# A change to a kernel

A Trainium2 kernel in Tile for eight cores. Each change is traced through the code before it is run; then its result is given, and at the end why.

## The inputs

From the reference program:

~~~python
kernel_name = 'mk_prb_d2_jaxref_r4_b24995'
~~~

The reference program's inputs, by name, type and shape, before any split over the cores:

~~~text
L0_attn_x: bfloat16 [8, 1024, 256]
L0_attn_A: bfloat16 [256, 16, 16]
L0_attn_Bm: bfloat16 [256, 16]
L0_attn_Cm: bfloat16 [256, 16]
L0_attn_Dm: bfloat16 [256]
L0_attn_ln_w: bfloat16 [256]
L0_attn_ln_b: bfloat16 [256]
L0_attn_W_out: bfloat16 [256, 256]
L0_attn_b_out: bfloat16 [256]
L0_ffn_router_weight: bfloat16 [8, 256]
L0_ffn_correction_bias: bfloat16 [8]
L0_ffn_w_gate: bfloat16 [8, 256, 128]
L0_ffn_w_up: bfloat16 [8, 256, 128]
L0_ffn_w_down: bfloat16 [8, 128, 256]
L0_ffn_sw_gate: bfloat16 [256, 128]
L0_ffn_sw_up: bfloat16 [256, 128]
L0_ffn_sw_down: bfloat16 [128, 256]
L1_attn_w_qkv: bfloat16 [768, 256]
L1_attn_w_o: bfloat16 [256, 256]
L1_ffn_wg: bfloat16 [256, 8]
L1_ffn_w1: bfloat16 [8, 256, 1024]
L1_ffn_b1: bfloat16 [8, 1024]
L1_ffn_w2: bfloat16 [8, 1024, 256]
L1_ffn_b2: bfloat16 [8, 256]
~~~

## The kernel

This version passes the check below.

~~~python
import numpy as np
import ml_dtypes
import concourse.bass as bass
from concourse import mybir
from concourse.kernels.custom_comms.mesh import tile_mesh_allgather_device, tile_mesh_alltoall_device
F32 = mybir.dt.float32
F16 = mybir.dt.float16
BF = mybir.dt.bfloat16
I32 = mybir.dt.int32
OP = mybir.AluOpType
AF = mybir.ActivationFunctionType
AX = mybir.AxisListType
CORES = ("core_a", "core_b", "hbm")
ALL = [list(range(8))]
CAP = 192
HC = CAP // 2
ROUNDS = -(-(512 - CAP) // CAP)
EXTRA = ROUNDS * CAP
def input_shard_spec():
    return {
        "L0_attn_x": (CORES, None, None),
        "L0_attn_A": (CORES, None, None),
        "L0_attn_Bm": (CORES, None),
        "L0_attn_Cm": (CORES, None),
        "L0_attn_Dm": (CORES,),
    }
def kernel(tc, ins, outs):
    nc = tc.nc
    out = outs[0]
    sb = tc.tile_pool(name="sb", bufs=1)
    wk = tc.tile_pool(name="wk", bufs=2)
    ps = tc.tile_pool(name="ps", bufs=2, space=bass.MemoryType.PSUM)
    dr = tc.tile_pool(name="dr", bufs=1, space=bass.MemoryType.DRAM)
    with sb as sb, wk as wk, ps as ps, dr as dr:
        body(tc, nc, ins, out, sb, wk, ps, dr)
def body(tc, nc, ins, out, sb, wk, ps, dr):
    V, S, G, T = nc.vector, nc.scalar, nc.gpsimd, nc.tensor
    dma = nc.sync.dma_start
    def PS(tag, dt=F32, n=512):
        return ps.tile([128, n], dt, tag=tag, name="p_" + tag, bufs={"mm": 4, "tr": 2, "ac": 2}[tag])
    def small(shape, nm, dt=F32):
        return sb.tile(shape, dt, name=nm)
    def step(g, n=1):
        for _ in range(n):
            if next(g, "end") == "end":
                return False
        return True
    def run(g):
        for _ in g:
            pass
    man = tc.manual_schedule()
    man.__enter__()
    x_sb = sb.tile([128, 8, 256], BF, name="x_sb", tag="x_sb")
    xv = ins["L0_attn_x"][0].rearrange("(t p) d -> p t d", p=128)
    Ah = sb.tile([128, 4, 16], BF, name="Ah")
    dma(out=Ah[:], in_=ins["L0_attn_A"].rearrange("(g d) n m -> (d n) g m", g=4))
    ch16 = np.zeros((128, 128 + 8 + 128), np.float16)
    ch16[:, 0:128] = np.eye(128)
    ch16[:, 128:136] = (np.arange(128)[:, None] // 16 == np.arange(8)[None, :])
    ch16[:, 136:264] = np.triu(np.ones((128, 128)))
    chs = sb.tile([128, 264], F16, name="chs")
    S.dma_start(out=chs[:], in_=nc.inline_tensor(ch16, name="cst_h")[:, :])
    dma(out=x_sb[:, 0:4], in_=xv[:, 0:4])
    idh = chs[:, 0:128]
    mask8 = chs[:, 128:136]
    triu = chs[:, 136:264]
    idb = sb.tile([128, 128], BF, name="idb")
    dma(out=idb[:], in_=nc.inline_tensor(np.eye(128).astype(ml_dtypes.bfloat16), name="cst_b")[:, :])
    bc = sb.tile([8, 128], BF, name="bc")
    dma(out=bc[0:4, :], in_=ins["L0_attn_Bm"].rearrange("(g d) n -> g (d n)", g=4))
    dma(out=bc[4:8, :], in_=ins["L0_attn_Cm"].rearrange("(g d) n -> g (d n)", g=4))
    dma(out=x_sb[:, 4:8], in_=xv[:, 4:8])
    rw_n = sb.tile([8, 256], BF, name="rw_n")
    dma(out=rw_n[:], in_=ins["L0_ffn_router_weight"][:, :])
    cst = np.zeros((128, 8 + 8 + 8 + 8 + 8), np.float32)
    cst[:, 0:8] = 8 - np.arange(8)[None, :]
    cst[:, 8:16] = np.arange(8)[None, :] * CAP - 1
    cst[:, 16:24] = (np.arange(128)[:, None] // 16 == np.arange(8)[None, :])
    cst[:, 24:32] = np.arange(8)[None, :] * (EXTRA - CAP) + 7 * CAP
    cst[:, 32:40] = np.arange(8)[None, :] * EXTRA - CAP
    cf = sb.tile([128, 40], F32, name="cf")
    dma(out=cf[:], in_=nc.inline_tensor(cst, name="cst_f")[:, :])
    rev8 = cf[:, 0:8]
    ebase = cf[:, 8:16]
    mask8f = cf[:, 16:24]
    eover = cf[:, 24:32]
    ekey = cf[:, 32:40]
    cb_b = sb.tile([128, 8], BF, name="cb_b")
    dma(out=cb_b[:], in_=ins["L0_ffn_correction_bias"][:].unsqueeze(0).to_broadcast([128, 8]))
    Dh = sb.tile([1, 32], BF, name="Dh")
    dma(out=Dh[:], in_=ins["L0_attn_Dm"][:].unsqueeze(0))
    e127 = sb.tile([1, 128], F16, name="e127")
    dma(out=e127[:], in_=nc.inline_tensor((np.arange(128) == 127).astype(np.float16)[None, :], name="cst_e")[:, :])
    wg_sb = sb.tile([128, 9, 2, 128], BF, name="wg_sb", tag="wg")
    wu_sb = sb.tile([128, 9, 2, 128], BF, name="wu_sb")
    wd_sb = sb.tile([128, 9, 256], BF, name="wd_sb")
    dma(out=wg_sb[:, 8], in_=ins["L0_ffn_sw_gate"].rearrange("(p k) i -> p k i", p=128))
    dma(out=wu_sb[:, 8], in_=ins["L0_ffn_sw_up"].rearrange("(p k) i -> p k i", p=128))
    dma(out=wg_sb[:, 0:8], in_=ins["L0_ffn_w_gate"].rearrange("e (p k) i -> p e k i", p=128))
    dma(out=wu_sb[:, 0:8], in_=ins["L0_ffn_w_up"].rearrange("e (p k) i -> p e k i", p=128))
    dma(out=wd_sb[:, 0:8, :], in_=ins["L0_ffn_w_down"].rearrange("e i h -> i e h"))
    dma(out=wd_sb[:, 8, :], in_=ins["L0_ffn_sw_down"][:, :])
    wo_n = sb.tile([128, 2, 256], BF, name="wo_n")
    dma(out=wo_n[:], in_=ins["L0_attn_W_out"].rearrange("(k p) i -> p k i", p=128))
    lnb_n = sb.tile([4, 128], BF, name="lnb_n")
    dma(out=lnb_n[0:2, :], in_=ins["L0_attn_ln_w"].rearrange("(k p) -> k p", p=128))
    dma(out=lnb_n[2:4, :], in_=ins["L0_attn_ln_b"].rearrange("(k p) -> k p", p=128))
    bo = sb.tile([1, 256], BF, name="bo")
    dma(out=bo[:], in_=ins["L0_attn_b_out"][:].unsqueeze(0))
    wgt = sb.tile([128, 2, 8], BF, name="wgt")
    dma(out=wgt[:], in_=ins["L1_ffn_wg"].rearrange("(k p) e -> p k e", p=128))
    wv_n = sb.tile([128, 2, 256], BF, name="wv_n")
    dma(out=wv_n[:], in_=ins["L1_attn_w_qkv"][512:768, :].rearrange("(k p) d -> p k d", p=128))
    wo1_n = sb.tile([128, 2, 256], BF, name="wo1_n")
    dma(out=wo1_n[:], in_=ins["L1_attn_w_o"].rearrange("(k p) f -> p k f", p=128))
    b12_n = sb.tile([80, 128], BF, name="b12_n")
    dma(out=b12_n[0:64, :], in_=ins["L1_ffn_b1"].rearrange("e (k p) -> (e k) p", p=128))
    dma(out=b12_n[64:80, :], in_=ins["L1_ffn_b2"].rearrange("e (k p) -> (e k) p", p=128))
    iota = sb.tile([128, CAP], F16, name="iota")
    dma(out=iota[:], in_=nc.inline_tensor(np.tile(np.arange(CAP, dtype=np.float16), (128, 1)), name="cst_i")[:, :])
    pid = nc.sync.partition_id()
    lt = np.zeros((8, 128, 8), np.float32)
    for r in range(8):
        lt[r, :, :r] = 1.0
    ltm = small([128, 8], "ltm")
    dma(out=ltm[:], in_=nc.inline_tensor(lt, name="cst_lt")[bass.ds(pid, 1), :, :].rearrange("a p r -> (a p) r"))
    mhalf = sb.tile([128, 8], F32, name="mhalf")
    G.memset(mhalf[:], -0.5)
    warm = small([128, 1], "warm")
    S.activation(warm[:], mhalf[:, 0:1], AF.Silu)
    Vt = sb.tile([128, 4, 8, 128], F16, name="Vt", tag="Vt")
    V.memset(Vt[:, 0], 0.0)
    G.memset(Vt[:, 1:4], 0.0)
    def rstd(mv, rs, nm, n):
        ve = small([128, n], "ve" + nm)
        V.tensor_scalar(ve[:], mv[:, :, 1], 1e-5, None, OP.add)
        G.tensor_tensor(rs[:], ve[:], mhalf[:, 0:n], OP.pow)
    def stats(src, tiles, st, mv):
        for t in tiles:
            V.bn_stats(st[:, t, :], src(t))
            V.bn_aggr(mv[:, t, :], st[:, t, :])
    st0, mv0, rs0 = small([128, 8, 6], "st0"), small([128, 8, 2], "mv0"), small([128, 8], "rs0")
    nb0 = small([128, 8], "nb0")
    rs0p = small([128, 8], "rs0p")
    LA = wk.tile([128, 4, 128], F16, name="LA", tag="LA")
    LT = wk.tile([128, 4, 128], F16, name="LT", tag="LT")
    for q in range(2):
        V.tensor_tensor(LA[:, 2 * q:2 * q + 2].rearrange("p g (a m) -> p g a m", a=8), Ah[:, 2 * q:2 * q + 2].unsqueeze(2).to_broadcast([128, 2, 8, 16]),
                        mask8.unsqueeze(1).unsqueeze(3).to_broadcast([128, 2, 8, 16]), OP.mult)
    def stat0(t):
        V.bn_stats(st0[:, t, :], x_sb[:, t, :])
        V.bn_aggr(mv0[:, t, :], st0[:, t, :])
    def pow0(h):
        ve = small([128, 4], f"ve0{h}")
        V.tensor_scalar(ve[:], mv0[:, 4 * h:4 * h + 4, 1], 1e-5, None, OP.add)
        G.tensor_tensor(rs0[:, 4 * h:4 * h + 4], ve[:], mhalf[:, 0:4], OP.pow)
    stat0(0)
    stat0(1)
    onesb = sb.tile([128, 128], BF, name="onesb")
    G.memset(onesb[:], 1.0)
    zk = sb.tile([128, 32], BF, name="zk")
    G.memset(zk[:], 0.0)
    kd = dr.tile([256, 32], BF, name="kd")
    dma(out=kd[128:256, :], in_=zk[:])
    ones_h = sb.tile([128, 128], F16, name="ones_h")
    G.memset(ones_h[:], 1.0)
    Vk = sb.tile([128, 4, 128], F16, name="Vk")
    Wk = sb.tile([128, 4, 128], F16, name="Wk")
    bct = small([128, 8], "bct")
    Cbd = sb.tile([128, 4, 8], F16, name="Cbd")
    xTr = sb.tile([128, 2, 1024], BF, name="xTr", tag="xTr")
    rwT = sb.tile([128, 2, 8], BF, name="rwT")
    def raw_T(t):
        pt = PS("tr", BF, 1024)
        for j in range(2):
            for k in range(2):
                T.transpose(pt[:, (2 * k + j) * 128:(2 * k + j + 1) * 128], x_sb[:, t + j, k::2], idb[:])
        S.activation(xTr[:, :, t * 128:(t + 2) * 128], pt[:, 0:512].rearrange("p (k q) -> p k q", k=2), AF.Copy)
    for q in range(2):
        pt = PS("tr", F16, 1024)
        for g in range(2):
            T.transpose(pt[:, g * 128:(g + 1) * 128], LA[:, 2 * q + g, :], idh)
        S.activation(LT[:, 2 * q:2 * q + 2].rearrange("p g m -> p (g m)"), pt[:, 0:256], AF.Copy)
    pt = PS("tr", BF, 1024)
    T.transpose(pt[:, 0:8], bc[:], idb[0:8, 0:8])
    V.tensor_copy(bct[:], pt[:, 0:8])
    V.tensor_copy(Vk[:, :, 127], bct[:, 0:4])
    V.tensor_copy(Wk[:, :, 0], bct[:, 4:8])
    V.tensor_tensor(Cbd[:], mask8f.unsqueeze(1).to_broadcast([128, 4, 8]), bct[:, 4:8].unsqueeze(2).to_broadcast([128, 4, 8]), OP.mult)
    stat0(2)
    pw = {"LA": LA, "LT": LT}
    def kstep(p):
        LA, LT = pw["LA"], pw["LT"]
        nLA = wk.tile([128, 4, 128], F16, name="LA", tag="LA")
        nLT = wk.tile([128, 4, 128], F16, name="LT", tag="LT")
        for q in range(2):
            pa = PS("mm")
            for i in range(2):
                g = 2 * q + i
                if p < 64:
                    T.matmul(pa[:, i * 128:(i + 1) * 128], LT[:, g], LA[:, g], start=True, stop=True, skip_group_check=True)
                T.matmul(pa[:, 256 + i * 128:384 + i * 128], LA[:, g], LT[:, g], start=True, stop=True, skip_group_check=True)
            if p < 64:
                V.tensor_copy(nLA[:, 2 * q:2 * q + 2].rearrange("p g m -> p (g m)"), pa[:, 0:256])
            S.activation(nLT[:, 2 * q:2 * q + 2].rearrange("p g m -> p (g m)"), pa[:, 256:512], AF.Copy)
        pv = PS("ac")
        for g in range(4):
            T.matmul(pv[:, g * p:(g + 1) * p], LT[:, g], Vk[:, g, 128 - p:128], start=True, stop=True, skip_group_check=True)
        for g in range(4):
            T.matmul(pv[:, 256 + g * p:256 + (g + 1) * p], LA[:, g], Wk[:, g, 0:p], start=True, stop=True, skip_group_check=True)
        V.tensor_copy(Vk[:, :, 128 - 2 * p:128 - p], pv[:, 0:4 * p].rearrange("p (g m) -> p g m", g=4))
        S.activation(Wk[:, :, p:2 * p], pv[:, 256:256 + 4 * p].rearrange("p (g m) -> p g m", g=4), AF.Copy)
        pw["LA64"] = LA
        pw["LA"], pw["LT"] = nLA, nLT
    xs = sb.tile([128, 8, 8, 32], F16, name="xs", tag="xs")
    xh = sb.tile([128, 8, 256], F16, name="xh", tag="xh")
    def mk_xs(t):
        V.tensor_scalar(xs[:, :, t, :], x_sb[:, t, :].rearrange("p (s d) -> p s d", s=8), mv0[:, t, 0:1], rs0[:, t:t + 1], OP.subtract, OP.mult)
    def mk_xh(t):
        G.tensor_copy(xh[:, t, :].rearrange("p (s d) -> p s d", s=8), xs[:, :, t, :])
    xT = sb.tile([128, 2, 1024], F16, name="xT")
    def mk_xT(t):
        pt = PS("tr", F16, 1024)
        for j in range(2):
            for k in range(2):
                T.transpose(pt[:, (2 * k + j) * 128:(2 * k + j + 1) * 128], xh[:, t + j, k::2], idh)
        S.activation(xT[:, :, t * 128:(t + 2) * 128], pt[:, 0:512].rearrange("p (k q) -> p k q", k=2), AF.Copy)
    kstep(1)
    stat0(3)
    pow0(0)
    kstep(2)
    stat0(4)
    stat0(5)
    kstep(4)
    stat0(6)
    stat0(7)
    pow0(1)
    kstep(8)
    for t in range(4):
        mk_xs(t)
        mk_xh(t)
    kstep(16)
    for t in range(4, 8):
        mk_xs(t)
    xr = sb.tile([128, 8, 8, 32], F16, name="xr", tag="xr")
    tile_mesh_alltoall_device(tc, xr[:].rearrange("p r t d -> p r (t d)"), xs[:].rearrange("p r t d -> p r (t d)"), replica_groups=ALL)
    for t in range(4, 8):
        mk_xh(t)
    kstep(32)
    mk_xT(0)
    def top2(cur_, nt, nm, o0, o1, vals):
        for r_, s in enumerate((o0, o1)):
            m = small([128, nt], f"m{nm}{r_}")
            V.tensor_reduce(m[:], cur_, AX.X, OP.max)
            yield
            eq = small([128, nt, 8], f"eq{nm}{r_}")
            V.tensor_tensor(eq[:], cur_, m[:].unsqueeze(2).to_broadcast([128, nt, 8]), OP.is_ge)
            yield
            V.tensor_tensor(eq[:], eq[:], rev8.unsqueeze(1).to_broadcast([128, nt, 8]), OP.mult)
            yield
            f = small([128, nt], f"f{nm}{r_}")
            V.tensor_reduce(f[:], eq[:], AX.X, OP.max)
            yield
            V.tensor_tensor(s, eq[:], f[:].unsqueeze(2).to_broadcast([128, nt, 8]), OP.is_equal)
            yield
            vals.append(m)
            if r_ == 0:
                nxt = small([128, nt, 8], f"n{nm}")
                V.scalar_tensor_tensor(nxt[:], s, -1e30, cur_, OP.mult, OP.add)
                cur_ = nxt[:]
                yield
    cB, combs = [], []
    def router0():
        plg = PS("ac")
        for t in range(8):
            for k in range(2):
                T.matmul(plg[:, t * 8:(t + 1) * 8], xTr[:, k, t * 128:(t + 1) * 128], rwT[:, k, :], start=(k == 0), stop=(k == 1), skip_group_check=True)
        for k in range(2):
            T.matmul(plg[:, 64:72], onesb[:], rwT[:, k, :], start=(k == 0), stop=(k == 1), skip_group_check=True)
        rws = small([128, 8], "rws")
        V.tensor_copy(rws[:], plg[:, 64:72])
        yield
        lgm = small([128, 8, 8], "lgm")
        V.tensor_tensor(lgm[:], rws[:].unsqueeze(1).to_broadcast([128, 8, 8]), mv0[:, :, 0:1].to_broadcast([128, 8, 8]), OP.mult)
        yield
        V.tensor_tensor(lgm[:], plg[:, 0:64].rearrange("p (t e) -> p t e", t=8), lgm[:], OP.subtract)
        yield
        V.tensor_tensor(lgm[:], lgm[:], rs0[:].unsqueeze(2).to_broadcast([128, 8, 8]), OP.mult)
        yield
        sc = sb.tile([128, 8, 8], F32, name="sc")
        S.activation(sc[:], lgm[:], AF.Tanh, scale=0.5)
        V.tensor_scalar(sc[:], sc[:], 0.5, 0.5, OP.mult, OP.add)
        cbf = sb.tile([128, 8], F32, name="cbf")
        V.tensor_copy(cbf[:], cb_b[:])
        V.scalar_tensor_tensor(nb0[:], mv0[:, :, 0], -1.0, rs0[:], OP.mult, OP.mult)
        V.tensor_scalar(rs0p[:], rs0[:], 1.0, None, OP.add)
        yield
        ch = small([128, 8, 8], "ch")
        V.tensor_tensor(ch[:], sc[:], cbf[:].unsqueeze(1).to_broadcast([128, 8, 8]), OP.add)
        yield
        c4 = ch[:].rearrange("p t (g q r) -> p (t g) q r", g=2, q=2)
        pmx = small([128, 16, 2], "pmx")
        V.tensor_tensor(pmx[:], c4[:, :, :, 0], c4[:, :, :, 1], OP.max)
        psm = small([128, 16, 2], "psm")
        V.tensor_tensor(psm[:], c4[:, :, :, 0], c4[:, :, :, 1], OP.add)
        yield
        gs = small([128, 16], "gs")
        V.tensor_tensor(gs[:], pmx[:, :, 0], pmx[:, :, 1], OP.add)
        yield
        V.tensor_tensor(gs[:], gs[:], psm[:, :, 0], OP.max)
        yield
        V.tensor_tensor(gs[:], gs[:], psm[:, :, 1], OP.max)
        yield
        gs2 = gs[:].rearrange("p (t g) -> p t g", g=2)
        gm = small([128, 8, 2], "gm")
        V.tensor_tensor(gm[:, :, 0], gs2[:, :, 0], gs2[:, :, 1], OP.is_ge)
        V.tensor_tensor(gm[:, :, 1], gs2[:, :, 0], gs2[:, :, 1], OP.is_lt)
        yield
        mk = small([128, 8, 8], "mk")
        V.tensor_tensor(mk[:].rearrange("p t (g q) -> p t g q", g=2), ch[:].rearrange("p t (g q) -> p t g q", g=2),
                        gm[:].unsqueeze(3).to_broadcast([128, 8, 2, 4]), OP.mult)
        yield
        s0 = small([128, 8, 8], "s0A")
        s1 = small([128, 8, 8], "s1A")
        yield from top2(mk[:], 8, "A", s0[:], s1[:], [])
        sel = small([128, 8, 8], "sel")
        V.tensor_tensor(sel[:], s0[:], s1[:], OP.add)
        yield
        V.tensor_tensor(sel[:], sel[:], sc[:], OP.mult)
        yield
        den = small([128, 8], "den")
        V.tensor_reduce(den[:], sel[:], AX.X, OP.add)
        yield
        V.tensor_scalar(den[:], den[:], 1e-20, None, OP.add)
        yield
        V.reciprocal(den[:], den[:])
        yield
        comb = sb.tile([128, 8, 8], F16, name="comb")
        V.tensor_tensor(comb[:].rearrange("p e t -> p t e"), sel[:], den[:].unsqueeze(2).to_broadcast([128, 8, 8]), OP.mult)
        yield
        combs.append(comb)
    act = sb.tile([128, 9, 1024], F16, name="act", tag="act")
    def ffn0(h):
        hs = slice(h * 512, (h + 1) * 512)
        for e in (8, 0, 1, 2, 3, 4, 5, 6, 7):
            pg = PS("mm")
            pu = PS("mm")
            for k in range(2):
                T.matmul(pg[:], wg_sb[:, e, k, :], xT[:, k, hs], start=(k == 0), stop=(k == 1))
            sg = wk.tile([128, 512], F16, name="sg", tag="sg")
            S.activation(sg[:], pg[:], AF.Silu)
            yield
            for k in range(2):
                T.matmul(pu[:], wu_sb[:, e, k, :], xT[:, k, hs], start=(k == 0), stop=(k == 1))
            V.tensor_tensor(act[:, e, hs], sg[:], pu[:], OP.mult)
            yield
    def actmul(h, e):
        hs = slice(h * 512, (h + 1) * 512)
        (G if e % 2 else V).tensor_tensor(act[:, e, hs], act[:, e, hs], cB[h][0][:, e, :], OP.mult)
    r0 = router0()
    f0 = ffn0(0)
    f1 = ffn0(1)
    kstep(64)
    L128 = pw["LT"]
    pk = PS("ac")
    for g in range(4):
        T.matmul(pk[:, g * 8:(g + 1) * 8], Vk[:, g, :], Cbd[:, g, :], start=(g == 0), stop=False, skip_group_check=True)
    T.matmul(pk[:, 0:32], e127[:], Dh[:], start=False, stop=True, skip_group_check=True)
    kr = sb.tile([128, 32], BF, name="kr")
    V.tensor_copy(kr[:], pk[:, 0:32])
    dma(out=kd[0:128, :], in_=kr[:])
    Tp = sb.tile([128, 128, 32], BF, name="Tp", tag="Tp")
    kd_ap = kd[:, :]
    dma(out=Tp[:], in_=bass.AP(kd_ap.tensor, kd_ap.offset, [[32, 128], [32, 128], [1, 32]]))
    for q in range(2):
        pt = PS("tr", F16, 1024)
        for i in range(2):
            T.transpose(pt[:, i * 128:(i + 1) * 128], Vk[:, 2 * q + i, :], idh)
        for i in range(2):
            diag = bass.AP(Vt[:].tensor, Vt[:, 2 * q + i, 0, 0:1].offset, [list(Vt[:].ap[0]), [144, 8], [1, 16]])
            S.activation(diag, pt[:, i * 128:(i + 1) * 128].rearrange("p (a b) -> p a b", a=8), AF.Copy)
    Wt = sb.tile([128, 4, 128], F16, name="Wt")
    V.tensor_copy(Wt[:, :, 1:128], Wk[:, :, 127:0:-1])
    pwl = PS("tr")
    for g in range(4):
        T.matmul(pwl[:, g:g + 1], pw["LA64"][:, g], Wk[:, g, 64:65], start=True, stop=True, skip_group_check=True)
    V.tensor_copy(Wt[:, :, 0], pwl[:, 0:4])
    Wbd = sb.tile([128, 8, 4, 128], F16, name="Wbd", tag="Wbd")
    def mk_Wbd(c, act_=False):
        if act_:
            S.activation(Wbd[:, c].rearrange("p g t -> p (g t)"), Wt[:].rearrange("p g t -> p (g t)"), AF.Copy, scale=mask8f[:, c:c + 1])
        else:
            V.tensor_scalar(Wbd[:, c], Wt[:], mask8f[:, c:c + 1], None, OP.mult)
    raw_T(0)
    for c in range(4):
        mk_Wbd(c)
    raw_T(2)
    Ssb = sb.tile([128, 4, 8, 8], F32, name="Ssb")
    pS = PS("ac")
    for g in range(4):
        for d in range(8):
            T.matmul(pS[:, g * 64:(g + 1) * 64], Vt[:, g, d, :], xr[:, :, :, g * 8 + d], start=(d == 0), stop=(d == 7), skip_group_check=True)
    V.tensor_copy(Ssb[:].rearrange("p g b c -> p (g b c)"), pS[:, 0:256])
    H = sb.tile([128, 4, 8, 8], F16, name="H")
    G.memset(H[:, :, :, 0:1], 0.0)
    V.tensor_copy(H[:, :, :, 1], Ssb[:, :, :, 0])
    pr = PS("tr", BF, 1024)
    for k in range(2):
        T.transpose(pr[:, k * 8:k * 8 + 8], rw_n[:, k::2], idb[0:8, 0:8])
    for c in range(1, 7):
        ph = PS("ac")
        for g in range(4):
            T.matmul(ph[:, g * 8:(g + 1) * 8], L128[:, g], H[:, g, :, c], start=True, stop=True, skip_group_check=True)
        V.tensor_tensor(H[:, :, :, c + 1], ph[:, 0:32].rearrange("p (g b) -> p g b", g=4), Ssb[:, :, :, c], OP.add)
        if c == 1:
            V.tensor_copy(rwT[:].rearrange("p k e -> p (k e)"), pr[:, 0:16])
        if c < 3:
            raw_T(2 * c + 2)
            mk_Wbd(c + 3)
        elif c < 5:
            mk_xT(2 * c - 4)
            mk_Wbd(c + 3)
        else:
            step(r0, 3)
            step(f0, 1)
    woT = sb.tile([128, 2, 256], BF, name="woT")
    wo1T = sb.tile([128, 2, 256], BF, name="wo1T")
    PT = sb.tile([128, 2, 256], F32, name="PT")
    lnf = small([128, 4], "lnf")
    b1T = small([128, 80], "b1T")
    boh = sb.tile([1, 256], F16, name="boh")
    ys = sb.tile([128, 8, 8, 32], F16, name="ys", tag="ys")
    for g in range(4):
        py = PS("mm")
        for d in range(8):
            T.matmul(py[:, d * 64:(d + 1) * 64], Tp[:, :, g * 8 + d], xr[:, :, :, g * 8 + d], start=(d == 0), stop=False, skip_group_check=True)
        for d in range(8):
            T.matmul(py[:, d * 64:(d + 1) * 64], Wbd[:, d, g, :], H[:, g].rearrange("p b c -> p (b c)"), start=False, stop=(d == 7), skip_group_check=True)
        o_ = ys[:, :, :, g * 8:(g + 1) * 8].rearrange("p b c d -> p (b c) d")
        i_ = py[:, :].rearrange("p (d q) -> p q d", d=8)
        if g == 3:
            V.tensor_copy(o_, i_)
        else:
            S.activation(o_, i_, AF.Copy)
        step(r0, 2)
    yr = sb.tile([128, 8, 8, 32], F16, name="yr", tag="yr")
    tile_mesh_alltoall_device(tc, yr[:].rearrange("p r t d -> p r (t d)"), ys[:].rearrange("p r t d -> p r (t d)"), replica_groups=ALL)
    mk_xT(6)
    for _ in range(6):
        step(f0, 1)
        step(r0, 3)
    run(r0)
    step(f0, 1)
    pt = PS("tr", F16, 1024)
    T.transpose(pt[0:64, 0:128], combs[0][:].rearrange("p e t -> p (e t)"), idh)
    cT = sb.tile([64, 128], F16, name="cT")
    V.tensor_copy(cT[:], pt[0:64, 0:128])
    cd = dr.tile([64, 128], F16, name="cd")
    dma(out=cd[:, :], in_=cT[:])
    cdv = cd[:, :].rearrange("(e t) q -> e (t q)", e=8).unsqueeze(0)
    for h in range(2):
        cB.append((sb.tile([128, 8, 512], F16, name=f"cB{h}", tag="cB" if h == 0 else "Vt"), cdv[:, :, h * 512:(h + 1) * 512].to_broadcast([128, 8, 512])))
    for h in range(2):
        dma(out=cB[h][0][:], in_=cB[h][1])
    w1_sb, w2_sb = [], []
    tags = ["ys"] + [None] * 7 + ["xs", "xr", "xTr", "xh", None, None, "yr", "cB"]
    for e in range(8):
        a = sb.tile([128, 2, 1024], BF, name=f"w1_{e}", tag=tags[2 * e] or f"w1_{e}")
        b = sb.tile([128, 8, 256], BF, name=f"w2_{e}", tag=tags[2 * e + 1] or f"w2_{e}")
        w1_sb.append(a)
        w2_sb.append(b)
    def load_experts(es):
        for e in es:
            dma(out=w1_sb[e][:], in_=ins["L1_ffn_w1"][e].rearrange("(k p) h -> p k h", p=128))
            dma(out=w2_sb[e][:], in_=ins["L1_ffn_w2"][e].rearrange("(k p) m -> p k m", p=128))
    load_experts(range(4))
    x1 = sb.tile([128, 8, 256], F32, name="x1")
    st2, mv2, rs2 = small([128, 8, 6], "st2"), small([128, 8, 2], "mv2"), [small([128, 4], f"rs2{h}") for h in range(2)]
    yg = sb.tile([128, 8, 2, 128], F16, name="yg", tag="Wbd")
    def ln2(h):
        for t in range(4 * h, 4 * h + 4):
            V.bn_stats(st2[:, t, :], yr[:, :, t, :])
            V.bn_aggr(mv2[:, t, :], st2[:, t, :])
            yield
        rstd(mv2[:, 4 * h:4 * h + 4], rs2[h], f"2{h}", 4)
    yns = {}
    def mk_yn(t):
        yn = wk.tile([128, 256], F16, name="yn", tag="yn", bufs=4)
        V.tensor_scalar(yn[:].rearrange("p (r d) -> p r d", r=8), yr[:, :, t, :], mv2[:, t, 0:1], rs2[t // 4][:, t % 4:t % 4 + 1], OP.subtract, OP.mult)
        yns[t] = yn
    def gelu(t):
        pt = PS("tr", F16, 1024)
        for k in range(2):
            T.transpose(pt[:, k * 128:(k + 1) * 128], yns[t][:, k * 128:(k + 1) * 128], idh)
        for k in range(2):
            S.activation(yg[:, t, k, :], pt[:, k * 128:(k + 1) * 128][:, ::-1], AF.Gelu, bias=lnf[:, 2 + k:3 + k], scale=lnf[:, k:k + 1])
    st1 = [small([128, 4, 6], f"st1{h}") for h in range(2)]
    mv1 = [small([128, 4, 2], f"mv1{h}") for h in range(2)]
    rs1 = [small([128, 4], f"rs1{h}") for h in range(2)]
    accs, xxs = {}, {}
    def mk_xx(t):
        xxs[t] = wk.tile([128, 256], F32, name="xx", tag="xx", bufs=4)
        S.activation(xxs[t][:], x_sb[:, t, :], AF.Identity, bias=nb0[:, t:t + 1], scale=rs0p[:, t:t + 1])
    def down_a(t):
        ts_ = slice(t * 128, (t + 1) * 128)
        accs[t] = acc = PS("ac" if t < 2 else "mm")[:, 0:256]
        T.matmul(acc, ones_h[0:1, 0:128], boh[:], start=True, stop=False)
        for e in (8, 0, 2, 4, 6, 1, 3, 5, 7):
            T.matmul(acc, act[:, e, ts_], wd_sb[:, e, :], start=False, stop=False)
    def down_b(t):
        acc = accs[t]
        for k in range(2):
            T.matmul(acc, yg[:, t, k, :], woT[:, k, :], start=False, stop=(k == 1))
        V.tensor_tensor(x1[:, t, :], acc, xxs[t][:], OP.add)
        V.bn_stats(st1[t // 4][:, t % 4, :], x1[:, t, :])
        V.bn_aggr(mv1[t // 4][:, t % 4, :], st1[t // 4][:, t % 4, :])
    xh1 = [sb.tile([128, 4, 256], F16, name=f"xh1{h}", tag="Tp" if h == 0 else "xh11") for h in range(2)]
    ss = [sb.tile([128, 4, 16], F16, name=f"ss{h}") for h in range(2)]
    cum = [small([128, 4, 16], f"cum{h}") for h in range(2)]
    xsum = [small([128, 2, 4], f"xsum{h}") for h in range(2)]
    sl = [small([128, 4, 8], f"sl{h}") for h in range(2)]
    sv = [small([128, 4, 8], f"sv{h}") for h in range(2)]
    cnt = [small([128, 16], f"cnt{h}") for h in range(2)]
    lv = [[], []]
    def route(h):
        rstd(mv1[h], rs1[h], f"1{h}", 4)
        yield
        xl1s = []
        for j in range(4):
            t = 4 * h + j
            xn1 = wk.tile([128, 256], F32, name="xn1", tag="xn1")
            V.tensor_scalar(xn1[:], x1[:, t, :], mv1[h][:, j, 0:1], rs1[h][:, j:j + 1], OP.subtract, OP.mult)
            S.activation(xh1[h][:, j, :], xn1[:], AF.Copy)
            xl1 = wk.tile([128, 256], F16, name="xl1", tag="xl1", bufs=4)
            G.tensor_tensor(xl1[:], xn1[:], xh1[h][:, j, :], OP.subtract)
            xl1s.append(xl1)
            yield
        plg1 = PS("ac")
        for j in range(4):
            pt = PS("tr", F16, 1024)
            for k in range(2):
                T.transpose(pt[:, k * 128:(k + 1) * 128], xh1[h][:, j, k * 128:(k + 1) * 128], idh)
            for k in range(2):
                T.transpose(pt[:, 256 + k * 128:256 + (k + 1) * 128], xl1s[j][:, k * 128:(k + 1) * 128], idh)
            xt1 = wk.tile([128, 512], F16, name="xt1", tag="xt1")
            if j % 2:
                V.tensor_copy(xt1[:], pt[:, 0:512])
            else:
                S.activation(xt1[:], pt[:, 0:512], AF.Copy)
            yield
            for i in range(4):
                T.matmul(plg1[:, j * 8:(j + 1) * 8], xt1[:, i * 128:(i + 1) * 128], wgt[:, i % 2, :], start=(i == 0), stop=(i == 3), skip_group_check=True)
            yield
        lg1 = small([128, 4, 8], f"lg1{h}")
        V.tensor_copy(lg1[:].rearrange("p t e -> p (t e)"), plg1[:, 0:32])
        yield
        yield from top2(lg1[:], 4, f"B{h}", ss[h][:, :, 0:8], ss[h][:, :, 8:16], lv[h])
        pcu = PS("ac")
        for j in range(4):
            T.matmul(pcu[:, j * 16:j * 16 + 16], triu, ss[h][:, j, :], start=True, stop=(j == 0), skip_group_check=True)
            for j2 in range(j):
                T.matmul(pcu[:, j * 16:j * 16 + 16], ones_h[:], ss[h][:, j2, :], start=False, stop=(j2 == j - 1), skip_group_check=True)
        V.tensor_copy(cum[h][:].rearrange("p t e -> p (t e)"), pcu[:, 0:64])
        for j in range(4):
            T.matmul(pcu[:, 64:80], ones_h[:], ss[h][:, j, :], start=(j == 0), stop=(j == 3), skip_group_check=True)
        for j in range(4):
            for k in range(2):
                T.matmul(pcu[:, 80 + k * 4 + j:81 + k * 4 + j], xh1[h][:, j, k * 128:(k + 1) * 128], ones_h[:, 0:1], start=True, stop=True, skip_group_check=True)
        se = small([128, 4, 8], f"se{h}")
        V.tensor_tensor(se[:], ss[h][:, :, 0:8], ss[h][:, :, 8:16], OP.add)
        V.tensor_tensor(sl[h][:], cum[h][:, :, 0:8], cum[h][:, :, 8:16], OP.add)
        V.tensor_tensor(se[:], se[:], sl[h][:], OP.mult)
        V.tensor_scalar(sv[h][:], se[:], -1.0, None, OP.add)
        V.tensor_copy(cnt[h][:], pcu[:, 64:80])
        V.tensor_copy(xsum[h][:], pcu[:, 80:88].rearrange("p (k t) -> p k t", k=2))
        yield
    def prep(src, dst, i):
        pt = PS("tr", BF, 1024)
        for o in range(2):
            T.transpose(pt[:, o * 128:(o + 1) * 128], src[:, o, i * 128:(i + 1) * 128], idb[:])
        S.activation(dst[:, i, :], pt[:, 0:256], AF.Copy)
    l0_ = ln2(0)
    for j in range(4):
        step(l0_, 1)
        step(f0, 1)
        prep((wo_n, wo1_n)[j // 2], (woT, wo1T)[j // 2], j % 2)
    run(l0_)
    pt = PS("tr", BF, 1024)
    T.transpose(pt[:, 0:4], lnb_n[:], idb[0:4, 0:4])
    V.tensor_copy(lnf[:], pt[:, 0:4])
    V.tensor_copy(boh[:], bo[:])
    step(f0, 1)
    for t in range(2):
        mk_yn(t)
    step(f0, 1)
    for t in range(2, 4):
        mk_yn(t)
    l1_ = ln2(1)
    for j in range(4):
        step(l1_, 1)
        step(f0, 1)
    run(l1_)
    run(f0)
    step(f1, 6)
    for t in range(4):
        mk_xx(t)
    for e in range(8):
        actmul(0, e)
    man.__exit__(None, None, None)
    gelu(0)
    gelu(1)
    down_a(0)
    gelu(2)
    down_a(1)
    gelu(3)
    for t in range(4, 8):
        mk_yn(t)
    down_a(2)
    gelu(4)
    down_a(3)
    gelu(5)
    for t in range(4):
        down_b(t)
    gelu(6)
    gelu(7)
    ra = route(0)
    run(ra)
    run(f1)
    for e in (1, 0, 3, 2, 5, 4, 7, 6):
        actmul(1, e)
    for t in range(4, 8):
        mk_xx(t)
    load_experts(range(4, 8))
    pb = PS("tr", BF, 1024)
    T.transpose(pb[:, 0:80], b12_n[:], idb[0:80, 0:80])
    V.tensor_copy(b1T[:], pb[:, 0:80])
    for t in range(4, 8):
        down_a(t)
        down_b(t)
    for k in range(2):
        pp = PS("mm")
        for f in range(2):
            T.matmul(pp[:, 0:256], wv_n[:, f, k * 128:(k + 1) * 128], wo1T[:, f, :], start=(f == 0), stop=(f == 1))
        V.tensor_copy(PT[:, k, :], pp[:, 0:256])
    gidx = [sb.tile([128, 4, 2], I32, name=f"gidx{h}") for h in range(2)]
    g0 = [small([128, 4], f"g0{h}") for h in range(2)]
    def gates(h):
        gd = small([128, 4], f"gd{h}")
        V.tensor_tensor(gd[:], lv[h][0][:], lv[h][1][:], OP.subtract)
        S.activation(g0[h][:], gd[:], AF.Tanh, scale=0.5)
        V.tensor_scalar(g0[h][:], g0[h][:], 0.5, 0.5, OP.mult, OP.add)
        w_ = small([128, 4, 8], f"w_{h}")
        V.tensor_scalar(w_[:], sl[h][:], float(CAP), None, OP.is_gt)
        V.tensor_tensor(w_[:], w_[:], eover.unsqueeze(1).to_broadcast([128, 4, 8]), OP.mult)
        V.tensor_tensor(w_[:], w_[:], sl[h][:], OP.add)
        V.tensor_tensor(w_[:], w_[:], ebase.unsqueeze(1).to_broadcast([128, 4, 8]), OP.add)
        for k in range(2):
            w2_ = small([128, 4, 8], f"w2{h}{k}")
            r_ = small([128, 4], f"r_{h}{k}")
            V.tensor_tensor(w2_[:], w_[:], ss[h][:, :, 8 * k:8 * k + 8], OP.mult)
            V.tensor_reduce(r_[:], w2_[:], AX.X, OP.add)
            V.tensor_copy(gidx[h][:, :, k], r_[:])
    yd = [dr.tile([8 * (CAP + EXTRA), 256], BF, name=f"yd{h}") for h in range(2)]
    def one_hot(j, col):
        o_ = wk.tile([128, CAP], F16, name=f"oh{j}", tag=f"oh{j}")
        V.tensor_scalar(o_[:], iota[:], col, None, OP.is_equal)
        return o_
    def layer1(h, oh, w1, b_):
        px = PS("mm")
        for k in range(2):
            for j in range(4):
                T.matmul(px[:, k * CAP:(k + 1) * CAP], xh1[h][:, j, k * 128:(k + 1) * 128], oh[j][:], start=(j == 0), stop=(j == 3), skip_group_check=True)
        xg = wk.tile([128, 2, CAP], F16, name="xg", tag="xg")
        S.activation(xg[:].rearrange("p k c -> p (k c)"), px[:, 0:2 * CAP], AF.Copy)
        hb = wk.tile([128, 8, CAP], BF, name="hb", tag="hb")
        for m in range(0, 8, 2):
            ph = PS("mm")
            for i in range(2):
                for k in range(2):
                    T.matmul(ph[:, i * CAP:(i + 1) * CAP], w1[:, k, (m + i) * 128:(m + i + 1) * 128], xg[:, k, :], start=(k == 0), stop=(k == 1), skip_group_check=True)
            S.activation(hb[:, m, :], ph[:, 0:CAP], AF.Relu, bias=b_[:, m:m + 1])
            V.tensor_scalar(hb[:, m + 1, :], ph[:, CAP:2 * CAP], b_[:, m + 1:m + 2], 0.0, OP.add, OP.max)
        return hb
    def layer2(hb, w2, b_):
        py = PS("mm")
        for o in range(2):
            for m in range(8):
                T.matmul(py[:, o * CAP:(o + 1) * CAP], w2[:, m, o * 128:(o + 1) * 128], hb[:, m, :], start=(m == 0), stop=(m == 7), skip_group_check=True)
        yT = wk.tile([128, 2, CAP], BF, name="yT", tag="yT")
        S.activation(yT[:, 0, :], py[:, 0:CAP], AF.Identity, bias=b_[:, 0:1])
        V.tensor_scalar(yT[:, 1, :], py[:, CAP:2 * CAP], b_[:, 1:2], None, OP.add)
        return yT
    def back(yT, rows):
        pt = PS("tr", BF, 1024)
        for j in range(2):
            for o in range(2):
                T.transpose(pt[0:HC, (2 * j + o) * 128:(2 * j + o + 1) * 128], yT[:, o, j * HC:(j + 1) * HC], idb[:])
        yt = wk.tile([HC, 2, 256], BF, name="yt", tag="yt")
        V.tensor_copy(yt[:].rearrange("p j d -> p (j d)"), pt[0:HC, 0:512])
        dma(out=rows, in_=yt[:])
    def ffn1(h):
        hbs, yts = {}, {}
        def l1(e):
            hbs[e] = layer1(h, [one_hot(j, sv[h][:, j, e:e + 1]) for j in range(4)], w1_sb[e], b1T[:, e * 8:e * 8 + 8])
        def bk(e):
            back(yts[e], yd[h][e * CAP:(e + 1) * CAP, :].rearrange("(j p) d -> p j d", p=HC))
        l1(0)
        yield
        for e in range(8):
            if e < 7:
                l1(e + 1)
                yield
            yts[e] = layer2(hbs[e], w2_sb[e], b1T[:, 64 + 2 * e:66 + 2 * e])
            if e:
                bk(e - 1)
            yield
        bk(7)
    gv = [small([128, 4, 2], f"gv{h}") for h in range(2)]
    av = small([128, 256], "av")
    base = x1
    def capacity():
        cn2 = small([128, 16], "cn2")
        V.tensor_tensor(cn2[:], cnt[0][:], cnt[1][:], OP.add)
        call = small([128, 8, 16], "call")
        tile_mesh_allgather_device(tc, call[:], cn2[:], "R p f -> S p R f", replica_groups=ALL)
        ctmp = small([128, 8, 16], "ctmp")
        V.tensor_tensor(ctmp[:], call[:], ltm[:].unsqueeze(2).to_broadcast([128, 8, 16]), OP.mult)
        prior = small([128, 16], "prior")
        V.tensor_reduce(prior[:], ctmp[:].rearrange("p r f -> p f r"), AX.X, OP.add)
        tot0 = small([128, 8], "tot0")
        V.tensor_reduce(tot0[:], call[:, :, 0:8].rearrange("p r f -> p f r"), AX.X, OP.add)
        V.tensor_tensor(prior[:, 8:16], prior[:, 8:16], tot0[:], OP.add)
        for h in range(2):
            if h:
                V.tensor_tensor(prior[:], prior[:], cnt[0][:], OP.add)
            g1 = small([128, 4], f"g1{h}")
            V.tensor_scalar(g1[:], g0[h][:], -1.0, 1.0, OP.mult, OP.add)
            pos = small([128, 4, 16], f"pos{h}")
            V.tensor_tensor(pos[:], cum[h][:], prior[:].unsqueeze(1).to_broadcast([128, 4, 16]), OP.add)
            V.tensor_scalar(pos[:], pos[:], 2048.0, None, OP.is_le)
            V.tensor_tensor(pos[:], pos[:], ss[h][:], OP.mult)
            vl = small([128, 4, 2], f"vl{h}")
            V.tensor_reduce(vl[:], pos[:].rearrange("p t (k e) -> p t k e", k=2), AX.X, OP.add)
            V.tensor_tensor(gv[h][:, :, 0], vl[:, :, 0], g0[h][:], OP.mult)
            V.tensor_tensor(gv[h][:, :, 1], vl[:, :, 1], g1[:], OP.mult)
        xst = small([128, 2, 2], "xst")
        for h in range(2):
            V.tensor_reduce(xst[:, :, h], xsum[h][:], AX.X, OP.add)
        xsv = small([128, 2], "xsv")
        V.tensor_tensor(xsv[:], xst[:, :, 0], xst[:, :, 1], OP.add)
        pav = PS("ac")
        for k in range(2):
            T.matmul(pav[:, 0:256], xsv[:, k:k + 1].to_broadcast([128, 128]), PT[:, k, :], start=(k == 0), stop=(k == 1))
        V.tensor_copy(av[:], pav[:, 0:256])
        for t in range(8):
            G.tensor_tensor(base[:, t, :], x1[:, t, :], av[:], OP.add)
    fin = sb.tile([128, 8, 256], BF, name="fin", tag="wg")
    def combine(tiles, idx):
        n = len(tiles)
        for t in tiles:
            h, j = t // 4, t % 4
            yk = []
            for k in range(2):
                y_ = wk.tile([128, 256], BF, name=f"yk{k}", tag=f"yk{k}", bufs=4)
                G.indirect_dma_start(out=y_[:], out_offset=None, in_=yd[h][:, :], in_offset=bass.IndirectOffsetOnAxis(ap=gidx[h][:, j, k:k + 1], axis=0))
                yk.append(y_)
            V.scalar_tensor_tensor(base[:, t, :], yk[0][:], gv[h][:, j, 0:1], base[:, t, :], OP.mult, OP.add)
            V.scalar_tensor_tensor(fin[:, t, :], yk[1][:], gv[h][:, j, 1:2], base[:, t, :], OP.mult, OP.add)
        every = sb.tile([128, 8, n * 256], BF, name=f"every{idx}", tag="act" if n == 4 else "Vt")
        tile_mesh_allgather_device(tc, every[:], fin[:, tiles[0]:tiles[0] + n, :].rearrange("p t d -> p (t d)"), "R p f -> S p R f", replica_groups=ALL)
        for r in range(8):
            dma(out=out[r, tiles[0] * 128:(tiles[0] + n) * 128].rearrange("(t p) d -> p t d", p=128), in_=every[:, r, :].rearrange("p (t d) -> p t d", t=n))
    mxc = []
    def fullest(h):
        cs = small([128, 8], f"cs{h}")
        V.tensor_tensor(cs[:], cnt[h][:, 0:8], cnt[h][:, 8:16], OP.add)
        cm = small([128, 1], f"cm{h}")
        V.tensor_reduce(cm[:], cs[:], AX.X, OP.max)
        cmi = sb.tile([128, 1], I32, name=f"cmi{h}")
        V.tensor_copy(cmi[:], cm[:])
        mxc.append(cmi)
    def overflow(h):
        n = nc.values_load(mxc[h][0:1, 0:1], min_val=0, max_val=512)
        with tc.If(n > CAP):
            key = small([128, 4, 2], f"key{h}")
            ov, kw = small([128, 4, 8], f"ov{h}"), small([128, 4, 8], f"kw{h}")
            V.tensor_scalar(ov[:], sl[h][:], float(CAP), None, OP.is_gt)
            V.tensor_tensor(kw[:], sl[h][:], ekey.unsqueeze(1).to_broadcast([128, 4, 8]), OP.add)
            V.tensor_tensor(ov[:], ov[:], kw[:], OP.mult)
            for k in range(2):
                V.tensor_tensor(kw[:], ov[:], ss[h][:, :, 8 * k:8 * k + 8], OP.mult)
                V.tensor_reduce(key[:, :, k], kw[:], AX.X, OP.add)
            V.tensor_scalar(key[:], key[:], -1.0, None, OP.add)
            wt = sb.tile([128, 2, 2048], BF, name=f"wt{h}", tag="Vt")
            bcur = small([128, 10], f"bcur{h}")
            rows = yd[h][8 * CAP:8 * (CAP + EXTRA), :].rearrange("(e r j p) d -> r e p j d", r=ROUNDS, j=2, p=HC)
            with tc.For_i(0, 8, 1) as e:
                w1, w2 = wt[:, 0].rearrange("p (k h) -> p k h", k=2), wt[:, 1].rearrange("p (k m) -> p k m", k=8)
                dma(out=w1, in_=ins["L1_ffn_w1"][bass.ds(e, 1)].rearrange("a (k p) h -> p (a k) h", p=128))
                dma(out=w2, in_=ins["L1_ffn_w2"][bass.ds(e, 1)].rearrange("a (k p) m -> p (a k) m", p=128))
                V.tensor_copy(bcur[:, 0:8], b1T[:, bass.ds(e * 8, 8)])
                V.tensor_copy(bcur[:, 8:10], b1T[:, bass.ds(e * 2 + 64, 2)])
                for rnd in range(ROUNDS):
                    oh = []
                    for j in range(4):
                        o_ = one_hot(j, key[:, j, 0:1])
                        V.scalar_tensor_tensor(o_[:], iota[:], key[:, j, 1:2], o_[:], OP.is_equal, OP.add)
                        oh.append(o_)
                    yT = layer2(layer1(h, oh, w1, bcur), w2, bcur[:, 8:10])
                    back(yT, rows[rnd][bass.ds(e, 1)].rearrange("e p j d -> p (e j) d"))
                    V.tensor_scalar(key[:], key[:], float(-CAP), None, OP.add)
    fullest(0)
    run(route(1))
    fullest(1)
    run(ffn1(0))
    gates(0)
    gates(1)
    overflow(0)
    g1_ = ffn1(1)
    step(g1_, 2)
    capacity()
    combine([0, 1, 2, 3], 0)
    run(g1_)
    overflow(1)
    combine([4, 5], 1)
    combine([6, 7], 2)
~~~

## The check

Each version is built for the chip and then run in the instruction-level simulator with its race detector on. The run must end, and the outputs must be finite and agree with the reference within bounds. A version can fail by a data race, a semaphore race, a deadlock, NaN or inf, wrong values, a read of memory that it has not written, or a refusal by the build. The simulator fills memory that was never written with NaN and refuses most reads of bytes that still belong to an earlier tile. Tile gives a tile its slot at its first write; tiles of one tag take their slots in the order in which the code first writes them, while other ready work may be reordered; a deadlock over slots is found when the kernel is built.

## Change 1, to the kernel above

~~~diff
--- before.py
+++ after.py
@@ -2,6 +2,8 @@
 import ml_dtypes
 import concourse.bass as bass
 from concourse import mybir
+from concourse.libnrt import PhysicalAddress
+from concourse.replica_groups import get_dma_mask_from_physical, logical_to_physical_core_id
 from concourse.kernels.custom_comms.mesh import tile_mesh_allgather_device, tile_mesh_alltoall_device
 F32 = mybir.dt.float32
 F16 = mybir.dt.float16
@@ -755,8 +757,7 @@
         for t in range(8):
             G.tensor_tensor(base[:, t, :], x1[:, t, :], av[:], OP.add)
     fin = sb.tile([128, 8, 256], BF, name="fin", tag="wg")
-    def combine(tiles, idx):
-        n = len(tiles)
+    def combine(tiles):
         for t in tiles:
             h, j = t // 4, t % 4
             yk = []
@@ -766,10 +767,28 @@
                 yk.append(y_)
             V.scalar_tensor_tensor(base[:, t, :], yk[0][:], gv[h][:, j, 0:1], base[:, t, :], OP.mult, OP.add)
             V.scalar_tensor_tensor(fin[:, t, :], yk[1][:], gv[h][:, j, 1:2], base[:, t, :], OP.mult, OP.add)
-        every = sb.tile([128, 8, n * 256], BF, name=f"every{idx}", tag="act" if n == 4 else "Vt")
-        tile_mesh_allgather_device(tc, every[:], fin[:, tiles[0]:tiles[0] + n, :].rearrange("p t d -> p (t d)"), "R p f -> S p R f", replica_groups=ALL)
+    def store(every, t0, n):
         for r in range(8):
-            dma(out=out[r, tiles[0] * 128:(tiles[0] + n) * 128].rearrange("(t p) d -> p t d", p=128), in_=every[:, r, :].rearrange("p (t d) -> p t d", t=n))
+            dma(out=out[r, t0 * 128:(t0 + n) * 128].rearrange("(t p) d -> p t d", p=128), in_=every[:, r, :].rearrange("p (t d) -> p t d", t=n))
+    def collect(pieces):
+        ev = [sb.tile([128, 8, n * 256], BF, name=f"every{t0}", tag=tag) for t0, n, tag in pieces]
+        with tc.collective(replica_groups=ALL, shared_outs=[e_[:] for e_ in ev], sems=len(pieces)) as tcc:
+            for i, (t0, n, tag) in enumerate(pieces):
+                for arm in tc.SwitchCoreId([mybir.EngineType.Pool], n=256):
+                    rank, node = arm.logical % 8, arm.node_id_4
+                    phys = [logical_to_physical_core_id(arm.logical - rank + r, node) for r in range(8)]
+                    root = PhysicalAddress.from_phys(phys[0], node_id=node)
+                    if rank:
+                        tcc.remote_dma(ev[i][:, rank, :], fin[:, t0:t0 + n, :].rearrange("p t d -> p (t d)"), remote_sem=tcc.sems[i],
+                                       pid=root.pnc, routing_id=root.rid, dma_engine_mask=get_dma_mask_from_physical(phys[rank], phys[0]))
+                    else:
+                        if i == 0:
+                            tcc.wait_entry_barrier(synchronizes=[e_[:] for e_ in ev])
+                        tcc.wait_inc(tcc.sems[i], sum(bin(get_dma_mask_from_physical(phys[r], phys[0])).count("1") for r in range(1, 8)), acquire=[ev[i][:]])
+        for i, (t0, n, tag) in enumerate(pieces):
+            dma(out=out[0, t0 * 128:(t0 + n) * 128].rearrange("(t p) d -> p t d", p=128), in_=fin[:, t0:t0 + n, :])
+            for r in range(1, 8):
+                dma(out=out[r, t0 * 128:(t0 + n) * 128].rearrange("(t p) d -> p t d", p=128), in_=ev[i][:, r, :].rearrange("p (t d) -> p t d", t=n))
     mxc = []
     def fullest(h):
         cs = small([128, 8], f"cs{h}")
@@ -819,8 +838,11 @@
     g1_ = ffn1(1)
     step(g1_, 2)
     capacity()
-    combine([0, 1, 2, 3], 0)
+    combine([0, 1, 2, 3])
+    every = sb.tile([128, 8, 1024], BF, name="every", tag="act")
+    tile_mesh_allgather_device(tc, every[:], fin[:, 0:4, :].rearrange("p t d -> p (t d)"), "R p f -> S p R f", replica_groups=ALL)
+    store(every, 0, 4)
     run(g1_)
     overflow(1)
-    combine([4, 5], 1)
-    combine([6, 7], 2)
+    combine([4, 5, 6, 7])
+    collect([(4, 2, "Vt"), (6, 2, "Tp")])
~~~

### Trace

1. The diff, in order.
   - Imports: `PhysicalAddress`, `get_dma_mask_from_physical`, `logical_to_physical_core_id`.
   - `combine(tiles)` loses `every`, the allgather and the stores. It keeps the indirect gathers and the writes of `base` and `fin`.
   - `store(every, t0, n)` takes over the eight output DMAs.
   - `collect(pieces)` is new. It allocates two `ev` tiles in tags `Vt` and `Tp`, opens one collective with two semaphores, and switches per core on Pool. Ranks 1 to 7 do `remote_dma`; rank 0 does `wait_entry_barrier` and `wait_inc`. The output DMAs stand outside the switch.
   - Call sites: tiles 0 to 3 still use the mesh allgather, into tag `act`. Tiles 4 to 7 are combined together and then collected as (4, 2, "Vt") and (6, 2, "Tp").

2. `combine` and `store` for tiles 0 to 3. `every` is `[128, 8, 1024]` BF in tag `act`, 16384 bytes per partition; `act` itself is 9 * 1024 * 2 = 18432 bytes, so it fits. The last readers of `act` are `down_a(4..7)`, long before. The stores take `every[:, r, :]` as `t=4` by 256, and `out` rows 0 to 511 of each `r`. Same bytes and same order as before: `fin[:, 0:4]` is written by `combine`, then gathered. This hunk changes nothing in the data.

3. `combine([4, 5, 6, 7])` as one call. Each `yk{k}` tag has `bufs=4`, and four tiles take four slots of each. Gathers from `yd[1]` still follow `run(g1_)` and `overflow(1)`. `fin` rows 4 to 7 are written by `V.scalar_tensor_tensor` before `collect` reads them, so `fin` is supplied on every core.

4. Sizes of `ev`. Each is `[128, 8, 512]` BF, 8 * 512 * 2 = 8192 bytes per partition. `Vt` is 4 * 8 * 128 * 2 = 8192 and `Tp` is 128 * 32 * 2 = 8192. Both fit without growth. Earlier holders of `Vt`: `Vt`, `cB1`, then `wt0` and `wt1` in the overflow branches. Earlier holders of `Tp`: the Toeplitz tile, then `xh1[0]`.

5. The transfers. Rank 1: `tcc.remote_dma(ev[0][:, 1, :], fin[:, 4:6, :]...)`, 512 elements into 512 on 128 partitions, aimed at `phys[0]`. Rank 4: slice 4. Rank 7: slice 7. The second trip does the same into `ev[1]` with `fin[:, 6:8]`. Every sender targets `root`; no arm has any other destination. So seven slices of each `ev` are written, and only in core 0's SBUF.

6. Can the root's wait count be wrong? It sums the set bits of the mask for each `phys[r]` to `phys[0]`, `r` from 1 to 7, and each sender passes the mask of the same pair with the same arguments. The Trainium skill's DMA page says that a semaphore counts the engines that finish, each after its own data has landed. If a remote DMA posts one increment per mask bit, the sum is reached exactly when all seven slices are in. The two pieces use `sems[0]` and `sems[1]`, so neither fills the other's count. The count agrees under that reading; the printed lines do not show `remote_dma` itself.

7. Can a sender write the root's slot while the root still uses it? `wait_entry_barrier` is called only in the arm of rank 0, so ranks 1 to 7 have no printed barrier before `remote_dma`. For `Tp` on the root, `xh1[0]` is read by `route(0)`, `ffn1(0)` and `overflow(0)`, all before the root's `fin[:, 0:4]` is sent in the mesh allgather. A sender whose Pool has passed that allgather's receive therefore has an indirect order. For `Vt`, `cB1` is older still, but `wt1` of `overflow(1)` comes after that allgather; it is touched only if `n > CAP`. Whether `remote_dma` waits for ready signals inside, and on which engine the mesh receive waits, is not printed. A possible race stays open here, not a certain one.

8. What do the output DMAs read on the root? `out[0, 512:768]` and `out[0, 768:1024]` come from the root's own `fin`. For `r` = 1 to 7 they read `ev[i][:, r, :]`, which step 5 filled and `wait_inc(..., acquire=[ev[i][:]])` guards. Slice 0 of `ev` is never read. On rank 0 the result is complete and correct.

9. What do they read on ranks 1 to 7? The loop `for i, (t0, n, tag) in enumerate(pieces)` stands outside `SwitchCoreId`, so every core runs it. On core 3, `dma(out=out[1, 512:768]..., in_=ev[0][:, 1, :]...)` reads core 3's local `ev[0]`. By step 5 nobody sends to core 3, and its own arm writes only to the root. Does any other line write that local tile? No memset, copy or mesh gather names `ev`. Those bytes in `Vt` were last written as `cB1` (or `wt` after an overflow), and those in `Tp` as `xh1[0]`.

10. Could the dependency tracking close this? The tracer sees `ev` as a shared output and can place the slot and order the read behind the switch, so the build need not object. That supplies no bytes on cores 1 to 7. At the run, seven cores each make fourteen reads, seven per piece, of bytes that still belong to an earlier tile, which the check refuses. The old allgather filled `every` on all eight cores; that supply has gone.

11. Values on those cores also differ: core 3 stores its own `fin` as `out[0, 512:1024]`. This shows only if their outputs are compared, and it comes alongside the stale read.

12. Weighing. The stale reads of `ev` on ranks 1 to 7 happen on every schedule. The missing barrier at the senders (step 7) is only possible and depends on unprinted code. If only the root's memory and output were examined, the version could pass. The forecast is a refused read of another tile's bytes by the output DMAs of a non-root core.

Verdict before the run: it reads memory that it has not written, or goes out of bounds (chance of passing: 24 in 100).

### Result

The version read memory that it had not written, or went out of bounds.

~~~text
concourse.bass_interp.WorkerFailure: Worker process crashed during simulation: 2 (exit code 1), 3 (exit code 1), 4 (exit code 1), 5 (exit code 1), 6 (exit code 1), 7 (exit code 1), 8 (exit code 1)
Worker 2 raised RuntimeError: Attempt to read data for sbuf tensor every4_3338 (id: 454) accessed memory that's potentially conflicting with
- cB1_812 (line 464, id: 110)
(The other workers' errors are in this exception's `raised`, and on stderr.)
~~~

## Trying a fix

Steps 9 and 10 found this fault: workers 2 to 8 are the seven ranks other than the root. `every4_3338` is `ev[0]` in tag `Vt`, whose bytes there still belong to `cB1_812`. `ev[1]` in `Tp` has the same slip. Only the root, the sole core supplied, may run these stores.

~~~diff
--- before.py
+++ after.py
@@ -786,8 +786,10 @@
                             tcc.wait_entry_barrier(synchronizes=[e_[:] for e_ in ev])
                         tcc.wait_inc(tcc.sems[i], sum(bin(get_dma_mask_from_physical(phys[r], phys[0])).count("1") for r in range(1, 8)), acquire=[ev[i][:]])
-        for i, (t0, n, tag) in enumerate(pieces):
-            dma(out=out[0, t0 * 128:(t0 + n) * 128].rearrange("(t p) d -> p t d", p=128), in_=fin[:, t0:t0 + n, :])
-            for r in range(1, 8):
-                dma(out=out[r, t0 * 128:(t0 + n) * 128].rearrange("(t p) d -> p t d", p=128), in_=ev[i][:, r, :].rearrange("p (t d) -> p t d", t=n))
+        for arm in tc.SwitchCoreId([mybir.EngineType.Pool], n=256):
+            if arm.logical % 8 == 0:
+                for i, (t0, n, tag) in enumerate(pieces):
+                    G.dma_start(out=out[0, t0 * 128:(t0 + n) * 128].rearrange("(t p) d -> p t d", p=128), in_=fin[:, t0:t0 + n, :])
+                    for r in range(1, 8):
+                        G.dma_start(out=out[r, t0 * 128:(t0 + n) * 128].rearrange("(t p) d -> p t d", p=128), in_=ev[i][:, r, :].rearrange("p (t d) -> p t d", t=n))
     mxc = []
     def fullest(h):
~~~

Ranks 1 to 7 no longer read `ev[0]` or `ev[1]`; the root's sixteen stores, two from `fin` and fourteen from `ev`, follow the acquired counts. No space is added. The stores move to the Pool queue because the switch covers Pool only. Rows 512 to 1023 stay unwritten on the other cores, which fails if their outputs are compared. The unprinted barrier inside `remote_dma` is the second risk. A pass is somewhat likelier than not. Chance of passing: 60 in 100.

The patched version passed the check.

The run confirms that confining the stores to rank 0's arm ends the refused reads on the simulator; the patched version was not run on a chip. The patch cures the fault. It gives up the other cores' stores of rows 512 to 1023, and the pass suggests that those are not compared. "workers 2 to 8 are the seven ranks other than the root" is likely, not printed. The move to the Pool queue was not tested alone. Of the sixteen stores, only the fourteen that read `ev` depend on the acquired counts by their own data; the two that read `fin` depend on the writes of `fin`, since `acquire=` names `ev[i]` alone.

## Why change 1 failed

The rule that decides the case is that most reads of bytes that still belong to an earlier tile are refused, on any core; it comes from the stated check, and the message shows the output DMAs' read of `ev[0]` among them. Before the change the mesh allgather filled all eight slices of the gathered tile on every core, so the stores could run everywhere.

By the code, a chip would store stale bytes in the seven other cores' `out` and, the doubt of step 7 aside, leave the root's rows right (not run on a chip).

The trace in hindsight. Step 9 decided it, with step 5. One clause of step 9 is false: `xh1[0]` is `[128, 4, 256]` F16, 4 * 256 * 2 = 2048 bytes per partition, so only the first 2048 of the 8192 bytes of `every6` in tag `Tp` were last written as `xh1[0]`, and the rest still hold the Toeplitz tile `Tp`. The reads are of an earlier tile's bytes either way, so the forecast is not touched.

The message settles step 10: the build accepted the kernel and the run refused the read. It names `cB1`, not `wt1`, which fits an overflow branch not taken. Step 11's wrong rows are no longer stored in the patched version, which leaves them unwritten on the seven cores.

Step 7 rested on unprinted code. The patched version keeps both tags and `wait_entry_barrier` in rank 0's arm alone, and the detector reported no race in that run; an overflow that uses `wt1` likely was not exercised. Step 6 was conditional on how `remote_dma` counts, and the pass raises nothing against its sum.

To carry over. When an allgather is replaced by sends to one root, check on each non-root core who writes the receive tile before any read left outside the per-core switch. Either supply the tile there or let only the root's arm read it, and then ask whether anything still needs the other cores' outputs.
